# A change to a kernel

A Trainium2 kernel in raw Bass for eight cores. Each change is traced through the code before it is run; then its result is given, and at the end why.

## The inputs

From the reference program:

~~~python
kernel_name = 'mk_seq_preln_d1_jaxref_1024_5deb16'
def setup_inputs(seed: int = 0):
    np.random.seed(seed)
    _w = jnp.asarray
    def _L0_attn_setup():
        import jax, jax.numpy as jnp
        import numpy as np
        HEAD_SIZE = 64
        key = jax.random.key(seed)
        ks = jax.random.split(key, 5)
        B, N, D, H, E, O = (2, 2048, 1024, 16, HEAD_SIZE, 1024)
        return {'query': jax.random.normal(ks[0], (B, N, D), dtype=jnp.float32), 'Wq': jax.random.normal(ks[1], (H, D, E), dtype=jnp.float32) / np.sqrt(D), 'Wk': jax.random.normal(ks[2], (H, D, E), dtype=jnp.float32) / np.sqrt(D), 'Wv': jax.random.normal(ks[3], (H, D, E), dtype=jnp.float32) / np.sqrt(D), 'Wp': jax.random.normal(ks[4], (H * E, O), dtype=jnp.float32) / np.sqrt(H * E), 'bp': jnp.zeros((O,), dtype=jnp.float32)}
    _L0_attn_in = _L0_attn_setup()
    def _L0_ffn_setup():
        import jax, jax.numpy as jnp
        import numpy as np
        THRESHOLD = 0.1
        key = jax.random.key(seed)
        k1, k2, k3 = jax.random.split(key, 3)
        B, S, D, E = (4, 4096, 1024, 8)
        inputs = jax.random.normal(k1, (B, S, D), dtype=jnp.float32)
        gate_w = jax.random.normal(k2, (D, E), dtype=jnp.float32) * 0.02
        gate_b = jnp.zeros((E,), dtype=jnp.float32)
        expert_w = jax.random.normal(k3, (E, D, D), dtype=jnp.float32) * 0.02
        expert_b = jnp.zeros((E, D), dtype=jnp.float32)
        return {'inputs': inputs, 'gate_w': gate_w, 'gate_b': gate_b, 'expert_w': expert_w, 'expert_b': expert_b}
    _L0_ffn_in = _L0_ffn_setup()
    _d = {
        "L0_attn_query": _L0_attn_in["query"],
        "L0_attn_Wq": _L0_attn_in["Wq"],
        "L0_attn_Wk": _L0_attn_in["Wk"],
        "L0_attn_Wv": _L0_attn_in["Wv"],
        "L0_attn_Wp": _L0_attn_in["Wp"],
        "L0_attn_bp": _L0_attn_in["bp"],
        "L0_ffn_gate_w": _L0_ffn_in["gate_w"],
        "L0_ffn_gate_b": _L0_ffn_in["gate_b"],
        "L0_ffn_expert_w": _L0_ffn_in["expert_w"],
        "L0_ffn_expert_b": _L0_ffn_in["expert_b"],
    }
    _x0 = _d["L0_attn_query"]
    _d["L0_attn_query"] = jax.random.normal(jax.random.fold_in(jax.random.key(seed), 1), (4, 4096, 1024), dtype=_x0.dtype)
    del _x0
    return _d
~~~

## The kernel

This version passes the check below. Parts that the changes do not touch are left out, as marked.

~~~python
import numpy as np
from contextlib import ExitStack
import concourse.bass as bass
import concourse.mybir as mybir
from concourse.bass_utils import run_bass_kernel_spmd
F32 = mybir.dt.float32
BF16 = mybir.dt.bfloat16
AF = mybir.ActivationFunctionType
ALU = mybir.AluOpType
AX = mybir.AxisListType.X
CFG_FULL = dict(D=1024, H=16, NSEQ=4096, QH=2048, NE=8)
def build_program(cfg):
    D, H, NSEQ, QH, NE = (cfg[k] for k in ("D", "H", "NSEQ", "QH", "NE"))
    DC = D // 128
    NP = H // 2
    NT = QH // 128
    TB = 512
    NTB = NSEQ // TB
    NQB = QH // TB
    NCH = NSEQ // 128
    NB = NP * NQB
    NS = NB * NCH
    NTASK = NE * 2
    NOST = 4
    NEST = 4
    nc = bass.Bass(trn_type="TRN2", target_bir_lowering=False)
    def dram_in(name, shape):
        return nc.dram_tensor(name, shape, F32, kind="ExternalInput").ap()
# ... lines 29 to 33 left out
    bp = dram_in("bp", [1, D])
# ... lines 35 to 37 left out
    be = dram_in("be", [NE, D])
    idn = dram_in("idn", [128, 128])
    sel = dram_in("sel", [128, 128])
    y = nc.dram_tensor("y", [QH, D], F32, kind="ExternalOutput").ap()
    Kd = nc.dram_tensor("Kd", [NP, 128, 2, NSEQ], BF16, kind="Internal").ap()
    Qd = nc.dram_tensor("Qd", [NP, 128, 2, QH], BF16, kind="Internal").ap()
    Vd = nc.dram_tensor("Vd", [NP, 128, NCH, 256], BF16, kind="Internal").ap()
    es = ExitStack()
    with es:
        def sb(name, shape, dt=F32):
            return es.enter_context(nc.sbuf_tensor(name, shape, dt))
        ident = sb("ident", [128, 128])
# ... lines 50 to 56 left out
        gwh = sb("gwh", [128, DC * NE], BF16)
        gwl = sb("gwl", [128, DC * NE], BF16)
        gbr = sb("gbr", [128, NE])
        s_all = sb("s_all", [128, NT * NE])
        gsc = sb("gsc", [128, 6 * NE + 8])
        sTb = sb("sTb", [8, 128])
        base = (nc.sbuf_base + 63) // 64 * 64
        K1 = 1024
        def at(name, off, shape, dt=F32):
            return nc.alloc_sbuf_tensor_at(name, shape, dt, offset=base + off)
# ... lines 67 to 75 left out
        oh = at("oh", 104 * K1, [128, NP * QH], BF16)
        ol = at("ol", 136 * K1, [128, NP * QH], BF16)
        wph = at("wph", 168 * K1, [128, DC * D], BF16)
        wpl = at("wpl", 184 * K1, [128, DC * D], BF16)
# ... lines 80 to 89 left out
        wst = [at("wst%d" % i, 184 * K1 + 4 * K1 * i, [128, D]) for i in range(2)]
        ost = [at("ost%d" % i, 192 * K1 + 2 * K1 * i, [128, 2 * TB], BF16) for i in range(NOST)]
        acc = at("acc", 0, [128, NT * D])
        bpr = at("bpr", 64 * K1, [128, D])
        weh = [at("weh0", 70 * K1, [128, DC * TB], BF16), at("weh1", 168 * K1, [128, DC * TB], BF16)]
        wel = [at("wel0", 78 * K1, [128, DC * TB], BF16), at("wel1", 176 * K1, [128, DC * TB], BF16)]
        est = [at("est%d" % i, 86 * K1 + 2 * K1 * i, [128, TB]) for i in range(NEST)]
        ln2 = at("ln2", 94 * K1, [128, D])
        besb = at("besb", 98 * K1, [NE, D])
        xh2 = at("xh2", 104 * K1, [128, DC * QH], BF16)
        xl2 = at("xl2", 136 * K1, [128, DC * QH], BF16)
        def psum(on, name, w):
            return on.enter_context(nc.psum_tensor(name, [128, w], F32))
# ... lines 103 to 114 left out
            psP = [psum(e1, "psP%d" % i, 1024) for i in range(2)]
        def sm(name):
            return es.enter_context(nc.semaphore(name))
        tTr, tG, tS, tP, tB, tPj, tX, tGm, tSt, tBe, tY = (
            sm(n) for n in ("tTr", "tG", "tS", "tP", "tB", "tPj", "tX", "tGm", "tSt", "tBe", "tY"))
        aRs, aHi, aW, aG, aE, aD, aO, aWp, aGe, aSc, aEw = (
            sm(n) for n in ("aRs", "aHi", "aW", "aG", "aE", "aD", "aO", "aWp", "aGe", "aSc", "aEw"))
        vIn, vSt, vLn, vLo, vW, vG, vP, vR, vN, vO, vWp = (
            sm(n) for n in ("vIn", "vSt", "vLn", "vLo", "vW", "vG", "vP", "vR", "vN", "vO", "vWp"))
        vX, vZ, vNm, vS, vBe, vEw, vY = (sm(n) for n in ("vX", "vZ", "vNm", "vS", "vBe", "vEw", "vY"))
        dC, dP0, dP7, dBp, dBe, dO = (sm(n) for n in ("dC", "dP0", "dP7", "dBp", "dBe", "dO"))
        dX = [sm("dX%d" % i) for i in range(2)]
        dW = [sm("dW%d" % i) for i in range(2)]
# ... lines 128 to 134 left out
        def gens(tb):
            out = [("k", p) for p in range(NP)]
            if tb < NQB:
                out += [("q", p) for p in range(NP)]
            return out + [("v", (h, t)) for h in range(2) for t in range(4)]
        def first_gen(tb):
            return 24 * min(tb, NQB) + 16 * max(tb - NQB, 0)
        NG = first_gen(NTB)
        NLN = NSEQ // 128
        def side(tb, j):
            return (4 * (tb + 1) + j // 4, j % 4) if tb + 1 < NTB and j < 16 else (None, None)
        def weight_chunk(tb, j):
            return 8 + j if tb == 0 and j < 16 else None
        WSRC = [wk] * 8 + [wq] * 8 + [wv] * 8
        WHI = [wkh] * 8 + [wqh] * 8 + [wvh] * 8
        WLO = [wkl] * 8 + [wql] * 8 + [wvl] * 8
        def wcols(q):
            c = q % 8
            return slice(c * D, (c + 1) * D)
        def xt_half(buf, L, h):
            return bass.AP(buf[(L // 4) % 2], h * 4 * TB + (L % 4) * 128, [[DC * TB, 128], [TB, 4], [1, 128]])
        def x2_half(buf, t, h):
            return bass.AP(buf, h * 4 * QH + t * 128, [[DC * QH, 128], [QH, 4], [1, 128]])
        def out_parts(g, kind):
            o = ost[g % NOST]
            if kind == "v":
                return tuple(bass.AP(o, z * 128, [[2 * TB, 128], [256, 4], [1, 128]]) for z in range(2))
            return o[:, 0:TB], o[:, TB:2 * TB]
        def ph(b, s):
            return pb[b][:, s * 1024 + 1:(s + 1) * 1024:2]
        def steps_after(B):
            return (B + 1) * NCH
        DRIP = 8
        DW_ = TB // DRIP
        def sync_prog(e):
            def x_tile(L):
                if L >= 2:
                    e.wait_ge(vLn, L - 1)
                e.dma_start(xst[L % 2][:, :], xin[L * 128:(L + 1) * 128, :]).then_inc(dX[L % 2], 16)
            def w_chunk(q):
                c = q % 8
                if q >= 2:
                    e.wait_ge(vW, q - 1)
                e.dma_start(wst[q % 2][:, :], WSRC[q][c * 128:(c + 1) * 128, :]).then_inc(dW[q % 2], 16)
            x_tile(0)
            w_chunk(0)
            e.dma_start(ident[:, :], idn[:, :]).then_inc(dC, 16)
            x_tile(1)
            w_chunk(1)
            e.dma_start(selm[:, :], sel[:, :]).then_inc(dC, 16)
            e.dma_start(gstg[:, :].rearrange("p (c g) -> p c g", c=DC),
                        gw[:, :].rearrange("(c dp) g -> dp c g", dp=128)).then_inc(dC, 16)
            e.dma_start(gbr[:, :], gb[:, :].broadcast_to([128, NE])).then_inc(dC, 16)
            x_tile(2)
            w_chunk(2)
            w_chunk(3)
            x_tile(3)
            for q in range(4, 8):
                w_chunk(q)
            def first_pair(tb, sem):
                e.dma_start(kb[0][:, :].rearrange("p (z n) -> p z n", z=2)[:, :, tb * TB:(tb + 1) * TB],
                            Kd[0, :, :, tb * TB:(tb + 1) * TB]).then_inc(sem, 16)
                e.dma_start(vb[0][:, tb * 1024:(tb + 1) * 1024].rearrange("p (c f) -> p c f", c=4),
                            Vd[0, :, tb * 4:(tb + 1) * 4, :]).then_inc(sem, 16)
            def stored(g):
                for s in range(NOST):
                    n = (g - s) // NOST + 1
                    if n > 0:
                        e.wait_ge(dS[s], 16 * n)
# ... lines 204 to 226 left out
            def q_block(B):
                p, qb = divmod(B, NQB)
                b = B % 3
                if B >= 3:
                    e.wait_ge(tS, (B - 2) * NCH)
                e.dma_start(qb_[b][:, :].rearrange("p (z n) -> p z n", z=2),
                            Qd[p, :, :, qb * TB:(qb + 1) * TB]).then_inc(dQ[b], 16)
            stored(first_gen(NQB) - 1)
            q_block(0)
            q_block(1)
            stored(NG - 5)
            first_pair(NTB - 1, dP7)
            stored(NG - 1)
            nwp = 0
            for B in range(NB):
                p, qb = divmod(B, NQB)
                if qb == 0 and p + 1 < NP:
                    if p == 0:
                        e.wait_ge(tG, NG)
                    else:
                        e.wait_ge(tP, NQB * NCH * p)
                    e.dma_start(kb[(p + 1) % 2][:, :].rearrange("p (z n) -> p z n", z=2),
                                Kd[p + 1, :, :, :]).then_inc(dKV[(p + 1) % 2], 16)
# ... lines 250 to 259 left out
            def res_tile(t):
                e.dma_start(acc[:, t * D:(t + 1) * D], xin[t * 128:(t + 1) * 128, :]).then_inc(dR[t // 8], 16)
            e.wait_ge(tP, NQB * NCH * (NP - 1))
            for t in range(8):
                res_tile(t)
            e.wait_ge(tS, NS)
            e.dma_start(bpr[:, :], bp[:, :].broadcast_to([128, D])).then_inc(dBp, 16)
            e.wait_ge(tP, NS)
            for t in range(8, NT):
                res_tile(t)
            def expert_chunk(ti, c):
                ei, h = divmod(ti, 2)
                n = ti * DC + c
                if n >= NEST:
                    e.wait_ge(vEw, n - NEST + 1)
                e.dma_start(est[n % NEST][:, :], we[ei, c * 128:(c + 1) * 128, h * TB:(h + 1) * TB]).then_inc(dE[n % NEST], 16)
            for c in range(NEST):
                expert_chunk(0, c)
            e.wait_ge(vO, NB)
            e.dma_start(besb[:, :], be[:, :]).then_inc(dBe, 16)
            for c in range(NEST, DC):
                expert_chunk(0, c)
            for ti in range(1, NTASK):
                for c in range(DC):
                    expert_chunk(ti, c)
                    if ti == NTASK - 1:
# ... lines 286 to 291 left out
        def y_tile(e, ti, t):
            h = ti % 2
            e.wait_ge(vY, ti * NT + t + 1)
            e.dma_start(y[t * 128:(t + 1) * 128, h * TB:(h + 1) * TB],
                        acc[:, t * D + h * TB:t * D + (h + 1) * TB]).then_inc(dO, 16)
        def tensor_prog(e):
            def mm3(out, lh, ll, rh, rl, start, stop):
                e.matmul(out, lh, rh, start=start, stop=False)
                e.matmul(out, lh, rl, start=False, stop=False)
                return e.matmul(out, ll, rh, start=False, stop=stop)
# ... lines 302 to 390 left out
            def spread(B):
                e.wait_ge(aD, B + 1)
                if B >= 1:
                    e.wait_ge(vR, DRIP * B)
                e.matmul(psB[:, :], selm[:, :], den[:, :], start=True, stop=True).then_inc(tB, 1)
            def attend(k):
                for n in (2 * k, 2 * k + 1):
                    values(n)
                for n in (2 * k, 2 * k + 1):
                    sums(n)
# ... lines 401 to 412 left out
            def project_out(t):
                ps = psP[t % 2]
                if t >= 2:
                    e.wait_ge(vX, t - 1)
                else:
                    e.wait_ge(aE, NS)
                if t == 0:
                    e.wait_ge(vWp, 16)
                if t % 4 == 0:
                    e.wait_ge(vO, NB - NQB + t // 4 + 1)
                for p in range(NP):
                    os = slice(p * QH + t * 128, p * QH + (t + 1) * 128)
                    for h in range(2):
                        ws = slice(p * D + h * TB, p * D + (h + 1) * TB)
                        r = mm3(ps[:, h * TB:(h + 1) * TB], oh[:, os], ol[:, os], wph[:, ws], wpl[:, ws],
                                p == 0, p == NP - 1)
                r.then_inc(tPj, 1)
            def transposes2(t):
                L = NLN + t
                e.wait_ge(vLn, L + 1)
                if t >= 1:
                    e.wait_ge(vLo, 2 * L)
                else:
                    e.wait_ge(vN, NB)
                for h in range(2):
                    for j in range(4):
                        c = h * 4 + j
                        r = e.transpose(psX[:, c * 128:(c + 1) * 128], ln2[:, c * 128:(c + 1) * 128], ident[:, :])
                    r.then_inc(tTr, 1)
            def gate(t):
                e.wait_ge(vLo, 2 * (NLN + t + 1))
                if t >= 1:
                    e.wait_ge(vZ, t)
                if t >= 2:
                    e.wait_ge(aSc, t - 1)
                else:
                    e.wait_ge(aD, NB)
                for c in range(DC):
                    xs = slice(c * QH + t * 128, c * QH + (t + 1) * 128)
                    r = mm3(psM[:, 0:NE], xh2[:, xs], xl2[:, xs], gwh[:, c * NE:(c + 1) * NE],
                            gwl[:, c * NE:(c + 1) * NE], c == 0, c == DC - 1)
                r.then_inc(tGm, 1)
            def gates_turned(t):
                e.wait_ge(vS, t + 1)
                e.wait_ge(vZ, min(t + 2, NT))
                e.transpose(psM[0:NE, 128:256], s_all[:, t * NE:(t + 1) * NE], ident[:, :]).then_inc(tSt, 1)
            def expert_bias(t, h):
                if h == 0:
                    e.wait_ge(aSc, t + 1)
                    e.wait_ge(dBe, 16)
                if 2 * t + h > 0:
                    e.wait_ge(vBe, 2 * t + h)
                else:
                    e.wait_ge(vR, DRIP * NB)
                e.matmul(psE[:, :], sTb[0:NE, :], besb[0:NE, h * TB:(h + 1) * TB],
                         start=True, stop=True).then_inc(tBe, 1)
            def expert_tile(ti, t):
                sl = ti % 2
                n = ti * NT + t
                out = psP[(n // 2) % 2][:, (n % 2) * 512:(n % 2 + 1) * 512]
                if n >= 4:
                    e.wait_ge(vY, n - 3)
                else:
                    e.wait_ge(vX, NT)
                if t == 0:
                    e.wait_ge(vEw, DC * (ti + 1))
                if ti == 0:
                    e.wait_ge(vLo, 2 * (NLN + t + 1))
                for c in range(DC):
                    xs = slice(c * QH + t * 128, c * QH + (t + 1) * 128)
                    ws = slice(c * TB, (c + 1) * TB)
                    r = mm3(out, xh2[:, xs], xl2[:, xs], weh[sl][:, ws], wel[sl][:, ws], c == 0, c == DC - 1)
                r.then_inc(tY, 1)
            for i in range(NT + 4):
                if i < NT:
                    project_out(i)
                else:
                    expert_tile(0, i - NT)
                if 4 <= i:
                    gates_turned(i - 4)
                    expert_bias(i - 4, 0)
                if 1 <= i <= NT:
                    transposes2(i - 1)
                if 4 <= i:
                    expert_bias(i - 4, 1)
                if 2 <= i <= NT + 1:
                    gate(i - 2)
            for n in range(4, NTASK * NT):
                expert_tile(n // NT, n % NT)
        def scalar_prog(a):
            def root(L):
                a.wait_ge(vSt, L + 1)
                a.activation(stats[:, 3:4], stats[:, 2:3], AF.Sqrt).then_inc(aRs, 1)
            def upper(L):
                for h in range(2):
                    a.wait_ge(tTr, 2 * L + h + 1)
                    a.copy(xt_half(xth, L, h), psT[L % 2][:, h * 512:(h + 1) * 512]).then_inc(aHi, 1)
            def weight(q):
                a.wait_ge(dW[q % 2], 16 * (q // 2 + 1))
                a.copy(WHI[q][:, wcols(q)], wst[q % 2][:, :]).then_inc(aW, 1)
            for q in range(2):
                weight(q)
# ... lines 515 to 518 left out
                    weight(q)
            a.wait_ge(dC, 64)
            a.copy(gwh[:, :], gstg[:, :]).then_inc(aW, 1)
            for tb in range(NTB):
                for j, (kind, k) in enumerate(gens(tb)):
                    g = first_gen(tb) + j
                    q = weight_chunk(tb, j)
                    if q is not None:
                        weight(q)
                    hi, _ = out_parts(g, kind)
                    a.wait_ge(tG, g + 1)
                    if g >= NOST:
                        a.wait_ge(dS[g % NOST], 16 * (g // NOST))
                    src = psG[g % 4][:, :]
                    if kind == "v":
                        src = src.rearrange("t (p f) -> t p f", p=4)
                    a.copy(hi, src).then_inc(aG, 1)
                    L, phase = side(tb, j)
                    if phase == 0:
# ... lines 538 to 542 left out
            def expo(n):
                a.wait_ge(tS, n + 1)
                if n >= 4:
                    a.wait_ge(tP, n - 3)
                a.activation(pb[n % 4].bitcast(F32)[:, :], psS[n % 2][:, :], AF.Exp,
                             bias=negs[:, 0:1], scale=0.125).then_inc(aE, 1)
            def take_sums(B):
                a.wait_ge(tP, steps_after(B))
                if B >= 1:
                    a.wait_ge(tB, B)
                a.copy(den[:, :], psD[:, :]).then_inc(aD, 1)
            def out_upper(B):
                p, qb = divmod(B, NQB)
                a.wait_ge(vN, B + 1)
                a.copy(oh[:, p * QH + qb * TB:p * QH + (qb + 1) * TB], onr[:, :]).then_inc(aO, 1)
            def proj_weight(i):
                c, h = divmod(i, 2)
                a.wait_ge(dWp[i % 2], 16 * (i // 2 + 1))
                a.copy(wph[:, c * D + h * TB:c * D + (h + 1) * TB], wpst[i % 2][:, :]).then_inc(aWp, 1)
# ... lines 562 to 574 left out
            def upper2(t):
                for h in range(2):
                    a.wait_ge(tTr, 2 * (NLN + t) + h + 1)
                    if h == 0:
                        a.wait_ge(tPj, t + 1)
                    a.copy(x2_half(xh2, t, h), psX[:, h * 512:(h + 1) * 512]).then_inc(aHi, 1)
            def gate_exp(t):
                a.wait_ge(vNm, t + 1)
                a.activation(gsc[:, NE:2 * NE], gsc[:, 0:NE], AF.Exp,
                             bias=gsc[:, 6 * NE:6 * NE + 1], scale=1.0).then_inc(aGe, 1)
            def gates_out(t):
                a.wait_ge(tSt, t + 1)
                if t >= 1:
                    a.wait_ge(tBe, 2 * t)
                a.copy(sTb[0:NE, :], psM[0:NE, 128:256]).then_inc(aSc, 1)
            def expert_weight(ti, c):
                n = ti * DC + c
                sl = ti % 2
                a.wait_ge(dE[n % NEST], 16 * (n // NEST + 1))
                if c == 0:
                    if ti == 0:
                        a.wait_ge(tP, NS)
                    elif ti == 1:
                        a.wait_ge(tPj, NT)
                    else:
                        a.wait_ge(tY, NT * (ti - 1))
                a.copy(weh[sl][:, c * TB:(c + 1) * TB], est[n % NEST][:, :]).then_inc(aEw, 1)
            for i in range(NT + 4):
                if i < NT:
                    root(NLN + i)
                if 4 <= i:
                    gates_out(i - 4)
                if 1 <= i <= NT:
                    upper2(i - 1)
                if 2 <= i <= NT + 1:
                    gate_exp(i - 2)
                if i < DC:
                    expert_weight(0, i)
            for ti in range(1, NTASK):
                for c in range(DC):
                    expert_weight(ti, c)
        def vector_prog(v):
            def statistics(L, x):
                for h in range(2):
                    v.bn_stats(bst[:, 6 * h:6 * h + 6], x[:, h * 512:(h + 1) * 512])
                v.drain()
                v.bn_aggr(stats[:, 0:2], bst[:, :])
                v.drain()
                v.tensor_add(stats[:, 4:5], stats[:, 1:2], eps[:, :])
                v.drain()
                v.reciprocal(stats[:, 2:3], stats[:, 4:5]).then_inc(vSt, 1)
            def normalize(L, x, out):
                v.wait_ge(aRs, L + 1)
                v.scalar_tensor_tensor(stats[:, 5:6], stats[:, 0:1], -1.0, stats[:, 3:4], ALU.mult, ALU.mult)
                v.drain()
                v.tensor_scalar(out, x, stats[:, 3:4], stats[:, 5:6], ALU.mult, ALU.add).then_inc(vLn, 1)
            def stats_x(L):
                v.wait_ge(dX[L % 2], 16 * (L // 2 + 1))
                v.drain()
                statistics(L, xst[L % 2][:, :])
            def norm_x(L):
                if L >= 2:
                    v.wait_ge(tTr, 2 * (L - 1))
                normalize(L, xst[L % 2][:, :], lnx[L % 2][:, :])
            def lower(L):
                for h in range(2):
                    v.wait_ge(aHi, 2 * L + h + 1)
                    v.tensor_tensor(xt_half(xtl, L, h), psT[L % 2][:, h * 512:(h + 1) * 512],
                                    xt_half(xth, L, h), ALU.subtract).then_inc(vLo, 1)
            def weight(q):
                v.wait_ge(aW, q + 1 if q < 8 else q + 2)
                v.tensor_tensor(WLO[q][:, wcols(q)], wst[q % 2][:, :], WHI[q][:, wcols(q)],
                                ALU.subtract).then_inc(vW, 1)
            v.memset(eps[:, :], 1e-5)
            v.memset(negs[:, :], -16.0)
            v.memset(ones[:, :], 1.0).then_inc(vIn, 1)
            for q in range(2):
                weight(q)
            for L in range(4):
# ... lines 654 to 656 left out
                for q in (2 + 2 * L, 3 + 2 * L) if L < 3 else ():
                    weight(q)
            v.wait_ge(aW, 9)
            v.tensor_tensor(gwl[:, :], gstg[:, :], gwh[:, :], ALU.subtract)
            for tb in range(NTB):
                for j, (kind, k) in enumerate(gens(tb)):
                    g = first_gen(tb) + j
                    q = weight_chunk(tb, j)
# ... lines 665 to 668 left out
                    if kind == "v":
                        src = src.rearrange("t (p f) -> t p f", p=4)
                    v.wait_ge(aG, g + 1)
                    v.tensor_tensor(lo, src, hi, ALU.subtract).then_inc(vG, 1)
                    L, phase = side(tb, j)
                    if phase == 0:
# ... lines 675 to 679 left out
            def split(n):
                b = n % 4
                v.wait_ge(aE, n + 1)
                v.tensor_tensor(pl[b][:, :], pb[b].bitcast(F32)[:, :], pb[b][:, 1:2048:2],
                                ALU.subtract).then_inc(vP, 1)
            def invert(B, i):
                if i == 0:
                    v.wait_ge(tB, B + 1)
                v.reciprocal(rec[:, i * DW_:(i + 1) * DW_], psB[:, i * DW_:(i + 1) * DW_]).then_inc(vR, 1)
            def scale_out(B):
                v.drain()
                if B >= 1:
                    v.wait_ge(aO, B)
                v.tensor_tensor(onr[:, :], psO[B % 2][:, :], rec[:, :], ALU.mult).then_inc(vN, 1)
            def out_lower(B):
                p, qb = divmod(B, NQB)
                os = slice(p * QH + qb * TB, p * QH + (qb + 1) * TB)
                v.wait_ge(aO, B + 1)
                v.tensor_tensor(ol[:, os], onr[:, :], oh[:, os], ALU.subtract).then_inc(vO, 1)
            def proj_weight(i):
                c, h = divmod(i, 2)
                ws = slice(c * D + h * TB, c * D + (h + 1) * TB)
                v.wait_ge(aWp, i + 1)
                v.tensor_tensor(wpl[:, ws], wpst[i % 2][:, :], wph[:, ws], ALU.subtract).then_inc(vWp, 1)
            for n in range(NS):
                B, c = divmod(n, NCH)
# ... lines 706 to 716 left out
                invert(NB - 1, i)
            scale_out(NB - 1)
            out_lower(NB - 1)
            def add_bias(t):
                if t == 0:
                    v.wait_ge(dBp, 16)
                if t % 8 == 0:
                    v.wait_ge(dR[t // 8], 16 * 8)
                o = acc[:, t * D:(t + 1) * D]
                v.tensor_tensor(o, o, bpr[:, :], ALU.add)
            def add_proj(t):
                o = acc[:, t * D:(t + 1) * D]
                v.wait_ge(tPj, t + 1)
                v.drain()
                v.tensor_tensor(o, o, psP[t % 2][:, :], ALU.add).then_inc(vX, 1)
            def lower2(t):
                for h in range(2):
                    v.wait_ge(aHi, 2 * (NLN + t) + h + 1)
                    v.tensor_tensor(x2_half(xl2, t, h), psX[:, h * 512:(h + 1) * 512], x2_half(xh2, t, h),
                                    ALU.subtract).then_inc(vLo, 1)
            Z, E_, G_, K_, W_, S_ = 0, NE, 2 * NE, 3 * NE, 4 * NE, 6 * NE
            def gate_max(t):
                v.wait_ge(tGm, t + 1)
                v.tensor_add(gsc[:, Z:Z + NE], psM[:, 0:NE], gbr[:, :]).then_inc(vZ, 1)
                v.drain()
                v.reduce_max(gsc[:, S_:S_ + 1], gsc[:, Z:Z + NE], axis=AX, negate=True).then_inc(vNm, 1)
            def gate_weights(t):
                v.wait_ge(aGe, t + 1)
                v.reduce_sum(gsc[:, S_ + 1:S_ + 2], gsc[:, E_:E_ + NE], axis=AX)
                v.drain()
                v.reciprocal(gsc[:, S_ + 2:S_ + 3], gsc[:, S_ + 1:S_ + 2])
                v.drain()
                v.tensor_scalar(gsc[:, G_:G_ + NE], gsc[:, E_:E_ + NE], gsc[:, S_ + 2:S_ + 3], None, ALU.mult)
                v.drain()
                v.tensor_single_scalar(gsc[:, K_:K_ + NE], gsc[:, G_:G_ + NE], 0.1, ALU.is_ge)
                v.drain()
                v.tensor_mul(gsc[:, W_:W_ + NE], gsc[:, G_:G_ + NE], gsc[:, K_:K_ + NE])
                v.drain()
                v.reduce_sum(gsc[:, S_ + 3:S_ + 4], gsc[:, W_:W_ + NE], axis=AX)
                v.drain()
                v.reciprocal(gsc[:, S_ + 4:S_ + 5], gsc[:, S_ + 3:S_ + 4])
                v.drain()
                v.tensor_scalar(s_all[:, t * NE:(t + 1) * NE], gsc[:, W_:W_ + NE],
                                gsc[:, S_ + 4:S_ + 5], None, ALU.mult).then_inc(vS, 1)
            def add_expert_bias(t, h):
                o = acc[:, t * D + h * TB:t * D + (h + 1) * TB]
                v.wait_ge(tBe, 2 * t + h + 1)
                v.tensor_tensor(o, o, psE[:, :], ALU.add).then_inc(vBe, 1)
            def expert_weight(ti, c):
                n = ti * DC + c
                sl = ti % 2
                v.wait_ge(aEw, n + 1)
                v.tensor_tensor(wel[sl][:, c * TB:(c + 1) * TB], est[n % NEST][:, :],
                                weh[sl][:, c * TB:(c + 1) * TB], ALU.subtract).then_inc(vEw, 1)
            def add_expert(ti, t):
                ei, h = divmod(ti, 2)
                n = ti * NT + t
                o = acc[:, t * D + h * TB:t * D + (h + 1) * TB]
                v.wait_ge(tY, n + 1)
                v.scalar_tensor_tensor(o, psP[(n // 2) % 2][:, (n % 2) * 512:(n % 2 + 1) * 512],
                                       s_all[:, t * NE + ei:t * NE + ei + 1], o,
                                       ALU.mult, ALU.add).then_inc(vY, 1)
            for t in range(2):
                add_bias(t)
            for i in range(NT + 4):
                if i < NT:
                    if i + 2 < NT:
                        add_bias(i + 2)
                    add_proj(i)
                    v.drain()
                    statistics(NLN + i, acc[:, i * D:(i + 1) * D])
                    if i >= 1:
                        v.wait_ge(tTr, 2 * (NLN + i))
                    normalize(NLN + i, acc[:, i * D:(i + 1) * D], ln2[:, :])
                else:
                    add_expert(0, i - NT)
                if 4 <= i:
                    add_expert_bias(i - 4, 0)
                if 1 <= i <= NT:
                    lower2(i - 1)
                if 4 <= i:
                    add_expert_bias(i - 4, 1)
                if 3 <= i <= NT + 2:
                    gate_weights(i - 3)
                if 2 <= i <= NT + 1:
                    gate_max(i - 2)
                if i < DC:
                    expert_weight(0, i)
            for n in range(4, NTASK * NT):
                ti, t = divmod(n, NT)
                add_expert(ti, t)
                if ti == 0 and t == 4:
                    for c in range(5):
                        expert_weight(1, c)
                elif ti + 1 < NTASK and t < DC:
                    expert_weight(ti + 1, t)
        block.sync(sync_prog)
        block.tensor(tensor_prog)
# ... lines 815 to 817 left out
def _prep_inputs(cfg, L0_attn_query, Wq, Wk, Wv, Wp, bp, gate_w, gate_b,
                 expert_w, expert_b):
    D, H, NSEQ, QH, NE = (cfg["D"], cfg["H"], cfg["NSEQ"], cfg["QH"], cfg["NE"])
    NP = H // 2
    x = np.ascontiguousarray(np.asarray(L0_attn_query, dtype=np.float32))
    B = x.shape[0]
# ... lines 824 to 861 left out
def kernel(L0_attn_query, L0_attn_Wq, L0_attn_Wk, L0_attn_Wv, L0_attn_Wp,
# ... lines 863 to 870 left out
    B, NSEQ, D, QH = 4, cfg["NSEQ"], cfg["D"], cfg["QH"]
# ... lines 872 to 877 left out
~~~

## The check

Each version is built for the chip and then run in the instruction-level simulator with its race detector on. The run must end, and the outputs must be finite and agree with the reference within bounds. A version can fail by a data race, a semaphore race, a deadlock, NaN or inf, wrong values, a read of memory that it has not written, or a refusal by the build. The simulator fills memory that was never written with NaN and refuses most reads of bytes that still belong to an earlier tile.

## Change 1, to the kernel above

~~~diff
--- before.py
+++ after.py
@@ -58,8 +58,11 @@
         gwl = sb("gwl", [128, DC * NE], BF16)
         gbr = sb("gbr", [128, NE])
         s_all = sb("s_all", [128, NT * NE])
-        gsc = sb("gsc", [128, 6 * NE + 8])
-        sTb = sb("sTb", [8, 128])
+        gex = sb("gex", [128, NT * NE])
+        gkp = sb("gkp", [128, NT * NE])
+        gsm = sb("gsm", [128, 4 * NT])
+        onesk = sb("onesk", [128, 128], BF16)
+        identb = sb("identb", [128, 128], BF16)
         base = (nc.sbuf_base + 63) // 64 * 64
         K1 = 1024
         def at(name, off, shape, dt=F32):
@@ -90,12 +93,17 @@
         wst = [at("wst%d" % i, 184 * K1 + 4 * K1 * i, [128, D]) for i in range(2)]
         ost = [at("ost%d" % i, 192 * K1 + 2 * K1 * i, [128, 2 * TB], BF16) for i in range(NOST)]
         acc = at("acc", 0, [128, NT * D])
-        bpr = at("bpr", 64 * K1, [128, D])
+        bp32 = at("bp32", 64 * K1, [128, D])
+        bph = at("bph", 68 * K1, [128, D], BF16)
+        bpk = at("bpk", 200 * K1, [128, D], BF16)
         weh = [at("weh0", 70 * K1, [128, DC * TB], BF16), at("weh1", 168 * K1, [128, DC * TB], BF16)]
         wel = [at("wel0", 78 * K1, [128, DC * TB], BF16), at("wel1", 176 * K1, [128, DC * TB], BF16)]
         est = [at("est%d" % i, 86 * K1 + 2 * K1 * i, [128, TB]) for i in range(NEST)]
-        ln2 = at("ln2", 94 * K1, [128, D])
-        besb = at("besb", 98 * K1, [NE, D])
+        ln2 = [at("ln2%d" % i, 94 * K1 + 4 * K1 * i, [128, D]) for i in range(2)]
+        be32 = at("be32", 184 * K1, [128, D])
+        bek = at("bek", 188 * K1, [128, D], BF16)
+        s128 = at("s128", 190 * K1, [128, NT * 128], BF16)
+        sT = at("sT", 194 * K1, [128, NT * 128], BF16)
         xh2 = at("xh2", 104 * K1, [128, DC * QH], BF16)
         xl2 = at("xl2", 136 * K1, [128, DC * QH], BF16)
         def psum(on, name, w):
@@ -115,13 +123,14 @@
             psP = [psum(e1, "psP%d" % i, 1024) for i in range(2)]
         def sm(name):
             return es.enter_context(nc.semaphore(name))
-        tTr, tG, tS, tP, tB, tPj, tX, tGm, tSt, tBe, tY = (
-            sm(n) for n in ("tTr", "tG", "tS", "tP", "tB", "tPj", "tX", "tGm", "tSt", "tBe", "tY"))
-        aRs, aHi, aW, aG, aE, aD, aO, aWp, aGe, aSc, aEw = (
-            sm(n) for n in ("aRs", "aHi", "aW", "aG", "aE", "aD", "aO", "aWp", "aGe", "aSc", "aEw"))
+        tTr, tG, tS, tP, tB, tPj, tGm, tSt, tBe, tY = (
+            sm(n) for n in ("tTr", "tG", "tS", "tP", "tB", "tPj", "tGm", "tSt", "tBe", "tY"))
+        aRs, aHi, aW, aG, aE, aD, aO, aWp, aGe, aSc, aEw, aBp, aBe = (
+            sm(n) for n in ("aRs", "aHi", "aW", "aG", "aE", "aD", "aO", "aWp", "aGe", "aSc", "aEw", "aBp", "aBe"))
         vIn, vSt, vLn, vLo, vW, vG, vP, vR, vN, vO, vWp = (
             sm(n) for n in ("vIn", "vSt", "vLn", "vLo", "vW", "vG", "vP", "vR", "vN", "vO", "vWp"))
-        vX, vZ, vNm, vS, vBe, vEw, vY = (sm(n) for n in ("vX", "vZ", "vNm", "vS", "vBe", "vEw", "vY"))
+        vX, vZ, vS, vSh, vBp, vBk, vBe, vEw, vY = (
+            sm(n) for n in ("vX", "vZ", "vS", "vSh", "vBp", "vBk", "vBe", "vEw", "vY"))
         dC, dP0, dP7, dBp, dBe, dO = (sm(n) for n in ("dC", "dP0", "dP7", "dBp", "dBe", "dO"))
         dX = [sm("dX%d" % i) for i in range(2)]
         dW = [sm("dW%d" % i) for i in range(2)]
@@ -185,6 +194,8 @@
             e.dma_start(gstg[:, :].rearrange("p (c g) -> p c g", c=DC),
                         gw[:, :].rearrange("(c dp) g -> dp c g", dp=128)).then_inc(dC, 16)
             e.dma_start(gbr[:, :], gb[:, :].broadcast_to([128, NE])).then_inc(dC, 16)
+            for r in (0, 32):
+                e.dma_start(bp32[r:r + 1, :], bp[:, :]).then_inc(dBp, 16)
             x_tile(2)
             w_chunk(2)
             w_chunk(3)
@@ -232,6 +243,7 @@
                 e.dma_start(qb_[b][:, :].rearrange("p (z n) -> p z n", z=2),
                             Qd[p, :, :, qb * TB:(qb + 1) * TB]).then_inc(dQ[b], 16)
             stored(first_gen(NQB) - 1)
+            e.wait_ge(vBp, 1)
             q_block(0)
             q_block(1)
             stored(NG - 5)
@@ -262,8 +274,6 @@
             e.wait_ge(tP, NQB * NCH * (NP - 1))
             for t in range(8):
                 res_tile(t)
-            e.wait_ge(tS, NS)
-            e.dma_start(bpr[:, :], bp[:, :].broadcast_to([128, D])).then_inc(dBp, 16)
             e.wait_ge(tP, NS)
             for t in range(8, NT):
                 res_tile(t)
@@ -275,10 +285,11 @@
                 e.dma_start(est[n % NEST][:, :], we[ei, c * 128:(c + 1) * 128, h * TB:(h + 1) * TB]).then_inc(dE[n % NEST], 16)
             for c in range(NEST):
                 expert_chunk(0, c)
-            e.wait_ge(vO, NB)
-            e.dma_start(besb[:, :], be[:, :]).then_inc(dBe, 16)
             for c in range(NEST, DC):
                 expert_chunk(0, c)
+            e.wait_ge(tPj, NT)
+            for r in (0, 32, 64):
+                e.dma_start(be32[r:r + NE, :], be[:, :]).then_inc(dBe, 16)
             for ti in range(1, NTASK):
                 for c in range(DC):
                     expert_chunk(ti, c)
@@ -424,8 +435,11 @@
                     os = slice(p * QH + t * 128, p * QH + (t + 1) * 128)
                     for h in range(2):
                         ws = slice(p * D + h * TB, p * D + (h + 1) * TB)
-                        r = mm3(ps[:, h * TB:(h + 1) * TB], oh[:, os], ol[:, os], wph[:, ws], wpl[:, ws],
-                                p == 0, p == NP - 1)
+                        mm3(ps[:, h * TB:(h + 1) * TB], oh[:, os], ol[:, os], wph[:, ws], wpl[:, ws],
+                            p == 0, False)
+                for h in range(2):
+                    r = e.matmul(ps[:, h * TB:(h + 1) * TB], onesk[:, :], bpk[:, h * TB:(h + 1) * TB],
+                                 start=False, stop=True)
                 r.then_inc(tPj, 1)
             def transposes2(t):
                 L = NLN + t
@@ -437,34 +451,34 @@
                 for h in range(2):
                     for j in range(4):
                         c = h * 4 + j
-                        r = e.transpose(psX[:, c * 128:(c + 1) * 128], ln2[:, c * 128:(c + 1) * 128], ident[:, :])
+                        r = e.transpose(psX[:, c * 128:(c + 1) * 128], ln2[t % 2][:, c * 128:(c + 1) * 128],
+                                        ident[:, :])
                     r.then_inc(tTr, 1)
             def gate(t):
                 e.wait_ge(vLo, 2 * (NLN + t + 1))
-                if t >= 1:
-                    e.wait_ge(vZ, t)
-                if t >= 2:
-                    e.wait_ge(aSc, t - 1)
-                else:
+                if t == 0:
                     e.wait_ge(aD, NB)
                 for c in range(DC):
                     xs = slice(c * QH + t * 128, c * QH + (t + 1) * 128)
-                    r = mm3(psM[:, 0:NE], xh2[:, xs], xl2[:, xs], gwh[:, c * NE:(c + 1) * NE],
+                    r = mm3(psM[:, t * NE:(t + 1) * NE], xh2[:, xs], xl2[:, xs], gwh[:, c * NE:(c + 1) * NE],
                             gwl[:, c * NE:(c + 1) * NE], c == 0, c == DC - 1)
                 r.then_inc(tGm, 1)
             def gates_turned(t):
-                e.wait_ge(vS, t + 1)
-                e.wait_ge(vZ, min(t + 2, NT))
-                e.transpose(psM[0:NE, 128:256], s_all[:, t * NE:(t + 1) * NE], ident[:, :]).then_inc(tSt, 1)
-            def expert_bias(t, h):
-                if h == 0:
-                    e.wait_ge(aSc, t + 1)
-                    e.wait_ge(dBe, 16)
-                if 2 * t + h > 0:
-                    e.wait_ge(vBe, 2 * t + h)
+                if t == 0:
+                    e.wait_ge(vSh, 1)
+                    e.wait_ge(vR, DRIP * NB)
+                if t >= 2:
+                    e.wait_ge(aSc, t - 1)
+                e.matmul((psM, psE)[t % 2][:, 128:256], s128[:, t * 128:(t + 1) * 128],
+                         identb[:, :], start=True, stop=True).then_inc(tSt, 1)
+            def expert_bias(h, t):
+                n = h * NT + t
+                if n == 0:
+                    e.wait_ge(aSc, NT)
+                    e.wait_ge(vBk, 2)
                 else:
-                    e.wait_ge(vR, DRIP * NB)
-                e.matmul(psE[:, :], sTb[0:NE, :], besb[0:NE, h * TB:(h + 1) * TB],
+                    e.wait_ge(vBe, n)
+                e.matmul(psE[:, :], sT[:, t * 128:(t + 1) * 128], bek[:, h * TB:(h + 1) * TB],
                          start=True, stop=True).then_inc(tBe, 1)
             def expert_tile(ti, t):
                 sl = ti % 2
@@ -473,7 +487,7 @@
                 if n >= 4:
                     e.wait_ge(vY, n - 3)
                 else:
-                    e.wait_ge(vX, NT)
+                    e.wait_ge(vX, NT - 1 + n // 2)
                 if t == 0:
                     e.wait_ge(vEw, DC * (ti + 1))
                 if ti == 0:
@@ -483,22 +497,22 @@
                     ws = slice(c * TB, (c + 1) * TB)
                     r = mm3(out, xh2[:, xs], xl2[:, xs], weh[sl][:, ws], wel[sl][:, ws], c == 0, c == DC - 1)
                 r.then_inc(tY, 1)
-            for i in range(NT + 4):
+            for i in range(NT + 2):
                 if i < NT:
                     project_out(i)
                 else:
                     expert_tile(0, i - NT)
-                if 4 <= i:
-                    gates_turned(i - 4)
-                    expert_bias(i - 4, 0)
                 if 1 <= i <= NT:
                     transposes2(i - 1)
-                if 4 <= i:
-                    expert_bias(i - 4, 1)
-                if 2 <= i <= NT + 1:
+                if i >= 2:
                     gate(i - 2)
-            for n in range(4, NTASK * NT):
-                expert_tile(n // NT, n % NT)
+            for n in range(2, NTASK * NT):
+                ti, t = divmod(n, NT)
+                expert_tile(ti, t)
+                if ti == 1:
+                    gates_turned(t)
+                elif ti in (2, 3):
+                    expert_bias(ti - 2, t)
         def scalar_prog(a):
             def root(L):
                 a.wait_ge(vSt, L + 1)
@@ -519,6 +533,10 @@
                     weight(q)
             a.wait_ge(dC, 64)
             a.copy(gwh[:, :], gstg[:, :]).then_inc(aW, 1)
+            a.wait_ge(dBp, 32)
+            for r in (0, 32):
+                a.copy(bph[r:r + 1, :], bp32[r:r + 1, :]).then_inc(aBp, 1)
+            a.copy(identb[:, :], ident[:, :]).then_inc(aBp, 1)
             for tb in range(NTB):
                 for j, (kind, k) in enumerate(gens(tb)):
                     g = first_gen(tb) + j
@@ -578,15 +596,18 @@
                     if h == 0:
                         a.wait_ge(tPj, t + 1)
                     a.copy(x2_half(xh2, t, h), psX[:, h * 512:(h + 1) * 512]).then_inc(aHi, 1)
-            def gate_exp(t):
-                a.wait_ge(vNm, t + 1)
-                a.activation(gsc[:, NE:2 * NE], gsc[:, 0:NE], AF.Exp,
-                             bias=gsc[:, 6 * NE:6 * NE + 1], scale=1.0).then_inc(aGe, 1)
+            def gate_exp():
+                a.wait_ge(vZ, 1)
+                a.activation(gex[:, :], gkp[:, :], AF.Exp).then_inc(aGe, 1)
             def gates_out(t):
                 a.wait_ge(tSt, t + 1)
-                if t >= 1:
-                    a.wait_ge(tBe, 2 * t)
-                a.copy(sTb[0:NE, :], psM[0:NE, 128:256]).then_inc(aSc, 1)
+                a.copy(sT[:, t * 128:(t + 1) * 128],
+                       (psM, psE)[t % 2][:, 128:256]).then_inc(aSc, 1)
+            def bias_upper():
+                a.wait_ge(dBe, 48)
+                a.wait_ge(vBk, 1)
+                for r in (0, 32, 64):
+                    a.copy(bek[r:r + NE, :], be32[r:r + NE, :]).then_inc(aBe, 1)
             def expert_weight(ti, c):
                 n = ti * DC + c
                 sl = ti % 2
@@ -599,18 +620,22 @@
                     else:
                         a.wait_ge(tY, NT * (ti - 1))
                 a.copy(weh[sl][:, c * TB:(c + 1) * TB], est[n % NEST][:, :]).then_inc(aEw, 1)
-            for i in range(NT + 4):
+            for i in range(NT + 1):
                 if i < NT:
                     root(NLN + i)
-                if 4 <= i:
-                    gates_out(i - 4)
-                if 1 <= i <= NT:
+                if i >= 1:
                     upper2(i - 1)
-                if 2 <= i <= NT + 1:
-                    gate_exp(i - 2)
                 if i < DC:
                     expert_weight(0, i)
-            for ti in range(1, NTASK):
+            gate_exp()
+            bias_upper()
+            for c in range(DC):
+                expert_weight(1, c)
+            for t in range(NT):
+                gates_out(t)
+                if t < DC:
+                    expert_weight(2, t)
+            for ti in range(3, NTASK):
                 for c in range(DC):
                     expert_weight(ti, c)
         def vector_prog(v):
@@ -647,6 +672,8 @@
                                 ALU.subtract).then_inc(vW, 1)
             v.memset(eps[:, :], 1e-5)
             v.memset(negs[:, :], -16.0)
+            v.memset(onesk[:, :], 1.0)
+            v.memset(bpk[:, :], 0.0)
             v.memset(ones[:, :], 1.0).then_inc(vIn, 1)
             for q in range(2):
                 weight(q)
@@ -658,6 +685,10 @@
                     weight(q)
             v.wait_ge(aW, 9)
             v.tensor_tensor(gwl[:, :], gstg[:, :], gwh[:, :], ALU.subtract)
+            v.wait_ge(aBp, 3)
+            v.drain()
+            v.tensor_copy(bpk[0:1, :], bph[0:1, :])
+            v.tensor_tensor(bpk[32:33, :], bp32[32:33, :], bph[32:33, :], ALU.subtract).then_inc(vBp, 1)
             for tb in range(NTB):
                 for j, (kind, k) in enumerate(gens(tb)):
                     g = first_gen(tb) + j
@@ -717,50 +748,62 @@
                 invert(NB - 1, i)
             scale_out(NB - 1)
             out_lower(NB - 1)
-            def add_bias(t):
-                if t == 0:
-                    v.wait_ge(dBp, 16)
+            def add_proj(t):
+                o = acc[:, t * D:(t + 1) * D]
                 if t % 8 == 0:
                     v.wait_ge(dR[t // 8], 16 * 8)
-                o = acc[:, t * D:(t + 1) * D]
-                v.tensor_tensor(o, o, bpr[:, :], ALU.add)
-            def add_proj(t):
-                o = acc[:, t * D:(t + 1) * D]
                 v.wait_ge(tPj, t + 1)
-                v.drain()
                 v.tensor_tensor(o, o, psP[t % 2][:, :], ALU.add).then_inc(vX, 1)
             def lower2(t):
                 for h in range(2):
                     v.wait_ge(aHi, 2 * (NLN + t) + h + 1)
                     v.tensor_tensor(x2_half(xl2, t, h), psX[:, h * 512:(h + 1) * 512], x2_half(xh2, t, h),
                                     ALU.subtract).then_inc(vLo, 1)
-            Z, E_, G_, K_, W_, S_ = 0, NE, 2 * NE, 3 * NE, 4 * NE, 6 * NE
-            def gate_max(t):
-                v.wait_ge(tGm, t + 1)
-                v.tensor_add(gsc[:, Z:Z + NE], psM[:, 0:NE], gbr[:, :]).then_inc(vZ, 1)
-                v.drain()
-                v.reduce_max(gsc[:, S_:S_ + 1], gsc[:, Z:Z + NE], axis=AX, negate=True).then_inc(vNm, 1)
-            def gate_weights(t):
-                v.wait_ge(aGe, t + 1)
-                v.reduce_sum(gsc[:, S_ + 1:S_ + 2], gsc[:, E_:E_ + NE], axis=AX)
-                v.drain()
-                v.reciprocal(gsc[:, S_ + 2:S_ + 3], gsc[:, S_ + 1:S_ + 2])
-                v.drain()
-                v.tensor_scalar(gsc[:, G_:G_ + NE], gsc[:, E_:E_ + NE], gsc[:, S_ + 2:S_ + 3], None, ALU.mult)
-                v.drain()
-                v.tensor_single_scalar(gsc[:, K_:K_ + NE], gsc[:, G_:G_ + NE], 0.1, ALU.is_ge)
-                v.drain()
-                v.tensor_mul(gsc[:, W_:W_ + NE], gsc[:, G_:G_ + NE], gsc[:, K_:K_ + NE])
-                v.drain()
-                v.reduce_sum(gsc[:, S_ + 3:S_ + 4], gsc[:, W_:W_ + NE], axis=AX)
-                v.drain()
-                v.reciprocal(gsc[:, S_ + 4:S_ + 5], gsc[:, S_ + 3:S_ + 4])
-                v.drain()
-                v.tensor_scalar(s_all[:, t * NE:(t + 1) * NE], gsc[:, W_:W_ + NE],
-                                gsc[:, S_ + 4:S_ + 5], None, ALU.mult).then_inc(vS, 1)
-            def add_expert_bias(t, h):
+            def by_tile(x, k=0):
+                return bass.AP(x, k * NT, [[4 * NT, 128], [1, NT], [0, NE]])
+            def grid(x):
+                return x[:, :].rearrange("p (t g) -> p t g", t=NT)
+            def gate_logits():
+                v.wait_ge(tGm, NT)
+                v.tensor_tensor(grid(gkp), psM[:, 0:NT * NE].rearrange("p (t g) -> p t g", t=NT),
+                                bass.AP(gbr, 0, [[NE, 128], [0, NT], [1, NE]]), ALU.add)
+                v.drain()
+                v.reduce_max(gsm[:, 0:NT], grid(gkp), axis=AX)
+                v.drain()
+                v.tensor_tensor(grid(gkp), grid(gkp), by_tile(gsm), ALU.subtract).then_inc(vZ, 1)
+            def gate_weights():
+                v.wait_ge(aGe, 1)
+                v.reduce_sum(gsm[:, 0:NT], grid(gex), axis=AX)
+                v.drain()
+                v.reciprocal(gsm[:, NT:2 * NT], gsm[:, 0:NT])
+                v.drain()
+                v.tensor_tensor(grid(gex), grid(gex), by_tile(gsm, 1), ALU.mult)
+                v.drain()
+                v.tensor_single_scalar(gkp[:, :], gex[:, :], 0.1, ALU.is_ge)
+                v.drain()
+                v.tensor_tensor(gkp[:, :], gkp[:, :], gex[:, :], ALU.mult)
+                v.drain()
+                v.reduce_sum(gsm[:, 2 * NT:3 * NT], grid(gkp), axis=AX)
+                v.drain()
+                v.reciprocal(gsm[:, 3 * NT:4 * NT], gsm[:, 2 * NT:3 * NT])
+                v.drain()
+                v.tensor_tensor(grid(s_all), grid(gkp), by_tile(gsm, 3), ALU.mult).then_inc(vS, 1)
+            def gate_parts():
+                def part(r):
+                    return bass.AP(s128, r, [[NT * 128, 128], [128, NT], [1, NE]])
+                v.tensor_copy(part(0), grid(s_all))
+                v.tensor_copy(part(32), grid(s_all))
+                v.drain()
+                v.tensor_tensor(part(64), grid(s_all), part(0), ALU.subtract).then_inc(vSh, 1)
+            def bias_lower():
+                v.wait_ge(aBe, 3)
+                v.tensor_tensor(bek[32:32 + NE, :], be32[32:32 + NE, :], bek[32:32 + NE, :],
+                                ALU.subtract).then_inc(vBk, 1)
+            def add_expert_bias(h, t):
+                n = h * NT + t
                 o = acc[:, t * D + h * TB:t * D + (h + 1) * TB]
-                v.wait_ge(tBe, 2 * t + h + 1)
+                v.wait_ge(tBe, n + 1)
+                v.drain()
                 v.tensor_tensor(o, o, psE[:, :], ALU.add).then_inc(vBe, 1)
             def expert_weight(ti, c):
                 n = ti * DC + c
@@ -776,39 +819,33 @@
                 v.scalar_tensor_tensor(o, psP[(n // 2) % 2][:, (n % 2) * 512:(n % 2 + 1) * 512],
                                        s_all[:, t * NE + ei:t * NE + ei + 1], o,
                                        ALU.mult, ALU.add).then_inc(vY, 1)
-            for t in range(2):
-                add_bias(t)
-            for i in range(NT + 4):
+            for i in range(NT + 1):
                 if i < NT:
-                    if i + 2 < NT:
-                        add_bias(i + 2)
                     add_proj(i)
                     v.drain()
                     statistics(NLN + i, acc[:, i * D:(i + 1) * D])
-                    if i >= 1:
-                        v.wait_ge(tTr, 2 * (NLN + i))
-                    normalize(NLN + i, acc[:, i * D:(i + 1) * D], ln2[:, :])
-                else:
-                    add_expert(0, i - NT)
-                if 4 <= i:
-                    add_expert_bias(i - 4, 0)
-                if 1 <= i <= NT:
+                    if i >= 2:
+                        v.wait_ge(tTr, 2 * (NLN + i - 1))
+                    normalize(NLN + i, acc[:, i * D:(i + 1) * D], ln2[i % 2][:, :])
+                if i >= 1:
                     lower2(i - 1)
-                if 4 <= i:
-                    add_expert_bias(i - 4, 1)
-                if 3 <= i <= NT + 2:
-                    gate_weights(i - 3)
-                if 2 <= i <= NT + 1:
-                    gate_max(i - 2)
                 if i < DC:
                     expert_weight(0, i)
-            for n in range(4, NTASK * NT):
+            v.wait_ge(tPj, NT)
+            v.memset(s128[:, :], 0.0)
+            v.memset(bek[:, :], 0.0).then_inc(vBk, 1)
+            gate_logits()
+            gate_weights()
+            v.drain()
+            for n in range(NTASK * NT):
                 ti, t = divmod(n, NT)
                 add_expert(ti, t)
-                if ti == 0 and t == 4:
-                    for c in range(5):
-                        expert_weight(1, c)
-                elif ti + 1 < NTASK and t < DC:
+                if n == 8:
+                    gate_parts()
+                    bias_lower()
+                if ti in (2, 3):
+                    add_expert_bias(ti - 2, t)
+                if ti + 1 < NTASK and t < DC:
                     expert_weight(ti + 1, t)
         block.sync(sync_prog)
         block.tensor(tensor_prog)
~~~

### Trace

1. Hunks in order.
- Allocation: gsc and sTb go; gex, gkp, gsm, onesk, identb come. bpr becomes bp32 (64K), bph (68K), bpk (200K). ln2 becomes two buffers (94K, 98K). besb becomes be32 (184K), bek (188K), s128 (190K), sT (194K).
- Semaphores: tX and vNm go; aBp, aBe, vSh, vBp, vBk come.
- Sync: two early bp loads, a vBp wait before q_block(0), bpr load removed, three be loads after tPj.
- Tensor: bias matmul inside project_out; gate into 16 column groups of psM; gates_turned and expert_bias moved to tasks 1 and 2/3; vX wait changed; loop NT+2.
- Scalar: bph and identb copies, one gate_exp, bias_upper, new tail order.
- Vector: memsets, bpk fill, batched gating, gate_parts, bias_lower, new order.

2. Space. The named area ends at 202K = 206848 bytes above base. Printed fixed tensors: ident 512, gwh 128, gwl 128, gbr 32, s_all 512, gex 512, gkp 512, gsm 256, onesk 256, identb 256 = 3104. The left-out fixed tensors used by name are selm 512, gstg 256, ones, eps, negs, bst, stats, about 1.2K if ones is bf16 128 wide. The estimate is near 211200, below the about 208 KiB that the Trainium skill's SBUF page gives as usable. The allocation lines 50-56, 67-75 and 80-89 are left out, so the total is not exact; nor can aliases of 64K-70K or 200K-202K be read directly. The old bpr load at 64K waited only `tS, NS`, which marks Q buffers as its predecessor; the new `e.wait_ge(vBp, 1)` stands before q_block(0), consistent with that.

3. Is the bp path ordered? Two DMAs raise dBp to 32; scalar waits 32, copies rows 0 and 32 into bph and makes identb (ident covered by `dC, 64`), aBp = 3. Vector waits 3, drains (covering the memset of bpk), fills row 0 and row 32 (both inputs on quadrant 1), vBp = 1. Neither dBp nor aBp depends on the Q load, so no cycle. project_out reads bpk after `vWp, 16`, raised later by vector.

4. project_out sum. At p = 0 start is true, then all stops are false, then `onesk` against bpk with start=False, stop=True. The halves sit in separate 2 KiB banks, so starts do not clear each other. The ones matrix sums 128 rows, of which only 0 and 32 are nonzero: high plus low of bp. tPj is on the last matmul; the skill's TensorE page says matmuls complete in program order.

5. ln2 doubling. normalize(i), i >= 2, waits `tTr, 2*(NLN+i-1)`. transposes2(i-2) ends with tTr = 2*(NLN+i-1): exact. At i = 15 the wait is 2*(NLN+14), the end of transposes2(13), the same buffer. Who held 98K-102K before? Old besb there waited `vO, NB`; vector writes ln2[1] after out_lower(NB-1) in its own program. add_proj loses a drain, but its add_bias producer is gone too; acc comes from DMA under dR.

6. Main loop progress. Tensor i: project_out(i), transposes2(i-1), gate(i-2). Vector i: add_proj(i), normalize(i), lower2(i-1). At i = 16 tensor runs expert_tile(0,0), waiting vX 15, vEw 8, vLo for tile 0, none needing later tensor work. transposes2(15) then feeds upper2(15) and lower2(15). At i = 17: expert_tile(0,1), then gate(15).
   Is `NT - 1 + n // 2` enough? n = 0,1 use psP[0], last used by project_out(14), freed at vX 15. n = 2,3 use psP[1], freed at vX 16. It is exact.

7. Gate columns. gate(t) writes psM[:, 8t:8t+8] with start at c = 0. Does a start lose earlier logits? The skill's PSUM page says first_mm clears bits, not data; earlier groups are finished and never accumulate again, so they stay readable. The first reader waits `tGm, NT`, so no vector read meets a tensor write in that bank. gate(0) keeps `aD, NB`.

8. Batched gating. by_tile strides [64,128],[1,16],[0,8] match gsm's 64 columns; gbr repeats by step 0. Within `gate_logits` and within `gate_weights` each dependent vector pair has a drain; between the two stands `v.wait_ge(aGe, 1)`. In gate_weights gkp is overwritten after gate_exp has read it. The last `v.drain()` precedes the use of s_all as a scalar operand.

9. Reuse of wpl (184K-200K). be32's DMA, both memsets and hence scalar's bek writes follow tPj 16, the last wpl read. Extents: be32 184-188, bek 188-190, s128 190-194, sT 194-198; wel1 ends at 184. No overlap.
   bek: memset raises vBk to 1; scalar waits dBe 48 and vBk 1, writes three row groups, aBe 3; vector turns rows 32-39 into the remainder, vBk 2. Tensor waits 2. Untouched rows are zero.
   s128: columns 0-7 and 32-39 high, 64-71 remainder, others zero. The products are s_hi·b_hi + s_hi·b_lo + s_lo·b_hi, as wanted. The drain before part(64) orders its read of part(0).

10. gates_turned. s128 as stationary against identb gives the transpose as fp32, 128 by 128, one bank. At t = 0 it waits vSh 1 (after every logit read) and vR for psE's earlier life. At t >= 2, `aSc, t-1` is gates_out(t-2), the same bank. Scalar therefore reads the other bank. The 16 copies fill sT; expert_bias n = 0 waits aSc 16, which also frees psE.

11. Could the tail deadlock? Vector n = 0..7 runs expert_weight(1,0..7); scalar reaches these after gate_exp and bias_upper, whose needs (vZ, dBe, vBk 1) precede n = 0. Sync issues the be loads before task 1 chunks and waits only tPj. At n = 8 bias_lower waits aBe 3, already due.
    Task 1, t = 0: tensor needs vEw 16 and vY 13, then vSh. Scalar gates_out(0) waits tSt 1, then expert_weight(2,0) waits tY 16 and est chunk 16 (vEw 13). Vector n = 16 then waits aEw 17. Middle t = 7: tensor waits aSc 6, scalar before it needs chunk 20, which needs vEw 17, from vector after add_expert(1,0). Progress holds. At t = 15 only gates_out remains.
    Task 2, t = 0: expert_tile, expert_bias(0,0), vector add_expert, then tBe 1, vBe 1, then expert_weight(3,0), whose scalar copy needs tY 32. The last bias, n = 31, waits vBe 31. No cycle.

12. acc order. add_expert_bias(h,t) follows add_expert on the same slice, with a drain between. The next write of that slice is a full two tasks later. y stores wait vY; the lines around their issue are partly left out, but every bias add falls in tasks 2 and 3, before the final task's vY counts.

13. Weighing. No ordering, count or value fault appears in the printed lines. The riskiest new access is the read of all 128 logit columns after sixteen starts in one bank, closed by `v.wait_ge(tGm, NT)` and by a start clearing bits only. The remaining doubt is the left-out address map around 64K and 200K and the near-full space. The forecast is a pass.

Verdict before the run: it passes the check (chance of passing: 83 in 100).

### Result

The version passed the check. It also gave the right result on a Trainium2 chip.

## Why change 1 passed

A near version failed with a data race:

~~~text
RaceCondition: Single-core race (core 0)
READ(s_all) without proper synchronization with prior op WRITE(s_all) which is DVE instruction #2021, but this READ is only synchronized with DVE instructions through #2020.
Prior Instruction I-40215 : DVE TensorTensor out=[dt.float32@s_all_set:[[128, 128], [1, 128]]] in=[dt.float32@gkp_set:[[128, 128], [1, 128]], dt.float32@gsm_set+48:[[64, 128], [1, 16], [0, 8]]] op=AluOpType.mult  update:S[vS]++1
[cut]
~~~

From that version to this one:

~~~diff
--- before.py
+++ after.py
@@ -467,7 +467,8 @@
                 if t == 0:
                     e.wait_ge(vSh, 1)
+                    e.wait_ge(vR, DRIP * NB)
                 if t >= 2:
                     e.wait_ge(aSc, t - 1)
-                e.matmul(psM[:, 128 + (t % 2) * 128:256 + (t % 2) * 128], s128[:, t * 128:(t + 1) * 128],
+                e.matmul((psM, psE)[t % 2][:, 128:256], s128[:, t * 128:(t + 1) * 128],
                          identb[:, :], start=True, stop=True).then_inc(tSt, 1)
             def expert_bias(h, t):
@@ -476,5 +477,4 @@
                     e.wait_ge(aSc, NT)
                     e.wait_ge(vBk, 2)
-                    e.wait_ge(vR, DRIP * NB)
                 else:
                     e.wait_ge(vBe, n)
@@ -603,5 +603,5 @@
                 a.wait_ge(tSt, t + 1)
                 a.copy(sT[:, t * 128:(t + 1) * 128],
-                       psM[:, 128 + (t % 2) * 128:256 + (t % 2) * 128]).then_inc(aSc, 1)
+                       (psM, psE)[t % 2][:, 128:256]).then_inc(aSc, 1)
             def bias_upper():
                 a.wait_ge(dBe, 48)
@@ -837,4 +837,5 @@
             gate_logits()
             gate_weights()
+            v.drain()
             for n in range(NTASK * NT):
                 ti, t = divmod(n, NT)
~~~

The closest risk is the hand-over of `s_all` inside the vector program. The last instruction of `gate_weights` writes `grid(s_all)` and raises vS. The next compute instruction is `add_expert(0, 0)`, which reads a column of `s_all` as its per-partition scalar. Its own wait, `v.wait_ge(tY, n + 1)`, does not order that write: no printed tensor wait names vS any longer, and `expert_tile(0, 0)` waits for vX, vEw and vLo. The line that orders them is `v.drain()` after `gate_weights()`.

The near version lacks that line. Its other differing lines move the turned gates from two 128-column blocks of `psM` to `psM` and `psE` and move the vR wait; none of them touches `s_all`. Its message names the `s_all` multiply as DVE #2021 and says the read is covered only through #2020; the last drain before it, in `gate_weights`, stands ahead of that multiply. The reading instruction is cut off, but the first instruction in the code to read `s_all` after that multiply is `add_expert(0, 0)`, and without the added drain only its tY wait stands between the two.

The rule is in the message and in the Trainium skill's VectorE page: program order on that engine does not make a read after a write safe, and a scalar operand written by the preceding instruction was measured stale.

In the kernel before the change, tile 0's weights were written at i = 3 and first read by the vector program at i = 16, with many drains between.

The trace in hindsight. The forecast was right. Step 8 decided it: "The last `v.drain()` precedes the use of s_all as a scalar operand" covers the hand-over whose write the near version's message reports, although step 13 ranked the psM logit read as riskier. Recounted and true: 3104 bytes in step 2, vX 15 and 16 in step 6, chunk 20 needing vEw 17 in step 11.

Steps 2 and 12 leaned on left-out lines: the unprinted fixed tensors, the aliases at 64K and 200K, and the issue of the y stores. The simulator pass settles the space total and address-map doubts for the build and the checker; the chip's right result was reported separately.

To carry over. When per-tile vector work is batched into one block just ahead of its first use, check that a drain or a semaphore wait orders the block's last write before the next vector instruction that reads it, above all as a per-partition scalar operand.
